# A change to a kernel

A Trainium2 kernel in raw Bass for eight cores. Each change is traced through the code before it is run; then its result is given, and at the end why.

## The inputs

From the reference program:

~~~python
kernel_name = 'mk_macaron_d1_jaxref_1024_28f417'
def setup_inputs(seed: int = 0):
    np.random.seed(seed)
    _w = jnp.asarray
    def _L0_attn_setup():
        import jax, jax.numpy as jnp
        import numpy as np
        D_MODEL = 1024
        NUM_HEADS = 16
        HEAD_DIM = D_MODEL // NUM_HEADS
        MAX_SEQ_LEN = 2048
        def _rope_tables(seq_len, head_dim):
            inv_freq = 1.0 / 10000.0 ** (jnp.arange(0, head_dim, 2, dtype=jnp.float32) / head_dim)
            pos = jnp.arange(seq_len, dtype=jnp.float32)
            freqs = jnp.einsum('i,j->ij', pos, inv_freq)
            return (jnp.cos(freqs), jnp.sin(freqs))
        def _apply_rope(x, cos_half, sin_half):
            x_even = x[..., ::2]
            x_odd = x[..., 1::2]
            rot_even = x_even * cos_half - x_odd * sin_half
            rot_odd = x_even * sin_half + x_odd * cos_half
            return jnp.stack([rot_even, rot_odd], axis=-1).reshape(x.shape)
        key = jax.random.key(seed)
        ks = jax.random.split(key, 9)
        B, S = (2, 2048)
        glorot = lambda k: jax.random.normal(k, (D_MODEL, D_MODEL), dtype=jnp.float32) * (1.0 / np.sqrt(D_MODEL))
        return {'x': jax.random.normal(ks[0], (B, S, D_MODEL), dtype=jnp.float32), 'wq': glorot(ks[1]), 'bq': jnp.zeros((D_MODEL,), jnp.float32), 'wk': glorot(ks[2]), 'bk': jnp.zeros((D_MODEL,), jnp.float32), 'wv': glorot(ks[3]), 'bv': jnp.zeros((D_MODEL,), jnp.float32), 'wo': glorot(ks[4]), 'bo': jnp.zeros((D_MODEL,), jnp.float32)}
    _L0_attn_in = _L0_attn_setup()
    def _L0_ffn_setup():
        import jax, jax.numpy as jnp
        import numpy as np
        NUM_EXPERTS = 8
        EXPERT_CAPACITY = 2.0
        DIM = 1024
        HIDDEN_DIM = 4096
        key = jax.random.key(seed)
        k_x, k_g, k_w1, k_w2 = jax.random.split(key, 4)
        n, t, d, f, e = (8, 1024, DIM, HIDDEN_DIM, NUM_EXPERTS)
        x = jax.random.normal(k_x, (n, t, d), dtype=jnp.float32)
        gate_w = jax.random.normal(k_g, (e, d), dtype=jnp.float32) * 0.02
        w1 = jax.random.normal(k_w1, (e, d, f), dtype=jnp.float32) * 0.02
        w2 = jax.random.normal(k_w2, (e, f, d), dtype=jnp.float32) * 0.02
        return {'x': x, 'gate_w': gate_w, 'w1': w1, 'w2': w2}
    _L0_ffn_in = _L0_ffn_setup()
    _d = {
        "L0_attn_x": _L0_attn_in["x"],
        "L0_attn_wq": _L0_attn_in["wq"],
        "L0_attn_bq": _L0_attn_in["bq"],
        "L0_attn_wk": _L0_attn_in["wk"],
        "L0_attn_bk": _L0_attn_in["bk"],
        "L0_attn_wv": _L0_attn_in["wv"],
        "L0_attn_bv": _L0_attn_in["bv"],
        "L0_attn_wo": _L0_attn_in["wo"],
        "L0_attn_bo": _L0_attn_in["bo"],
        "L0_ffn_gate_w": _L0_ffn_in["gate_w"],
        "L0_ffn_w1": _L0_ffn_in["w1"],
        "L0_ffn_w2": _L0_ffn_in["w2"],
    }
    _x0 = _d["L0_attn_x"]
    _d["L0_attn_x"] = jax.random.normal(jax.random.fold_in(jax.random.key(seed), 1), (8, 4096, 1024), dtype=_x0.dtype)
    del _x0
    return _d
~~~

## The kernel

This version passes the check below. Parts that the changes do not touch are left out, as marked.

~~~python
import numpy as np
from contextlib import ExitStack
from itertools import chain, count
import concourse.bass as bass
import concourse.mybir as mybir
from concourse.bass import IndirectOffsetOnAxis
from concourse.bass_utils import run_bass_kernel_spmd
F32 = mybir.dt.float32
BF16 = mybir.dt.bfloat16
U32 = mybir.dt.uint32
I32 = mybir.dt.int32
ALU = mybir.AluOpType
AF = mybir.ActivationFunctionType
AX = mybir.AxisListType.X
S_LEN, D, H, DH, E, FF = 4096, 1024, 16, 64, 8, 4096
NT = S_LEN // 128
# ... lines 17 to 19 left out
def host_consts():
# ... lines 21 to 30 left out
    for it in range(SEARCH):
# ... lines 32 to 34 left out
    tokval = np.zeros((128, NT, E, 2), np.float32)
    tokval[..., 0] = np.arange(NT)[None, :, None]
    tokval[..., 1] = np.arange(128)[:, None, None]
    c["tokval"] = tokval.reshape(128, NT * E * 2)
    c["sel4"] = np.repeat(np.eye(4, dtype=np.float32), 128, axis=1)
    c["eps"] = np.full((128, 1), 1e-5, np.float32)
# ... lines 41 to 46 left out
CONST_SPECS = {
    "ident": ([128, 128], F32, BF16), "identf": ([128, 128], F32, F32),
    "blk": ([128, 128], F32, BF16), "tri": ([128, 128], F32, BF16),
    "iota128": ([128, 128], F32, BF16), "iota8": ([128, 8], F32, BF16),
    "masks": ([128, 3 * SEARCH], U32, U32),
    "sel4": ([4, 512], F32, BF16), "eps": ([128, 1], F32, F32),
}
FFN_COUNTS = {
    "_ini": 128, "_tv": 16,
    "_ldx0": 128, "_ldx1": 128, "_ldx2": 128, "_ldx3": 128, "_xst0": 176, "_xst1": 176, "_xst2": 160,
    "_var": 32, "_sd": 32, "_xn": 32, "_trD": 32, "_trE": 32, "_gts": 32,
    "_sx": 1, "_ex": 1, "_pr": 1, "_prT": 1, "_cn": 15, "_ct": 15, "_rt": 1, "_of": 1, "_ps": 1, "_pT": 1,
    "_lA": 16, "_lM": 16, "_ls": 8, "_gat": 1024, "_xiD": 8, "_xiE": 8, "_xt": 896,
    "_hp": 256, "_gel": 256, "_yp": 128, "_yev": 128,
    "_sca0": 512, "_sca1": 512, "_sca2": 512, "_sca3": 512,
    "_w1l0": 352, "_w1l1": 352, "_w1l2": 336, "_w1l3": 336, "_w1l4": 336, "_w1l5": 336,
    "_w2A": 1024, "_w2B": 1024,
}
ATTN_SEMS = (
# ... lines 66 to 72 stand in the diff
    return 4 * (c + 1)
def first_step(gp):
    c, p = gp // 8, gp % 8
    return 16 * c * (c + 1) + p * pair_steps(c)
def stream(c):
    ca, co = c + 1, c - 1
    if c == 7:
        yield from (("apply", 22, 0), ("stats", 23, 0), ("pause", 0, 0), ("root", 23, 0), ("gate", 22, 0),
                    ("apply", 23, 0), ("pause", 0, 0), ("pause", 0, 0), ("gate", 23, 0))
    if c < 7:
        for j in range(4):
            t = {0: 4 * co - 2, 3: 4 * co}.get(j, -1)
            for part in range(6):
                if part == 0 and t >= 0:
                    yield "apply", t, 0
                yield "proj", 4 * ca + j, part
                if part == 0 and t >= 0:
                    yield "stats", t + 1, 0
                if part == 3 and t >= 0:
                    yield "root", t + 1, 0
                    yield "gate", t, 0
                if part == 5 and t >= 0:
                    yield "apply", t + 1, 0
                if j == 1 and part == 1 and co >= 1:
                    yield "gate", 4 * co - 1, 0
            if co >= 0 and j >= 2:
                t = 4 * co + 2 * (j - 2)
                yield "out", t, 0
                yield "out", t, 1
                yield "stats", t, 0
                yield "out", t + 1, 0
                yield "root", t, 0
# ... lines 105 to 125 stand in the diff
UNIT_TURN = [UNIT_BANK[:u].count(b) for u, b in enumerate(UNIT_BANK)]
def copies_on_scalar(c):
    return c <= 1
def sums_on_gpsimd(c):
    return c <= 0
PIECES = [sum(UNIT_PIECES.get(kind, 0) for kind, _i, _part in stream(c)) for c in range(8)]
AHEAD = [40, 40, 40, 40, 40, 40, 0, 0]
AHEAD_FIRST = 24
def fill_due(c, t):
    steps = 8 * pair_steps(c)
    first = sum(PIECES[:c]) + (AHEAD[c - 1] if c >= 1 else AHEAD_FIRST)
    last = sum(PIECES[:c + 1]) + AHEAD[c]
    begin = 3 * steps // 8 if c == 7 else 0
    length = steps - begin - (10 if c >= 6 else 0)
    early = 5 if c == 7 else 0
    if t < begin:
        return first + min(early, (t + 1) * early // (steps // 4))
    return first + max(early, min(last - first, early + (t + 1 - begin) * (last - first - early) // length))
# ... lines 144 to 147 left out
    for kind, i, part in stream(c):
# ... lines 149 to 154 left out
def build_program():
# ... lines 156 to 168 left out
    cdram["tokval"] = nc.dram_tensor("c_tokval", [128, NT * E * 2], F32, kind="ExternalInput").ap()
# ... lines 170 to 174 left out
    v_d = nc.dram_tensor("v_d", [8, 128, NT, 130], BF16, kind="Internal").ap()
# ... lines 176 to 178 left out
    def semaphores(stage, names):
        return {n: es.enter_context(nc.semaphore(stage + n)) for n in names}
    G = semaphores("", ("c_ld", "c_ldg", "wbf"))
    csb = {}
    for k, (sh, dt, sbdt) in CONST_SPECS.items():
        csb[k] = es.enter_context(nc.sbuf_tensor("s_" + k, sh, sbdt))
    csb["gateT"] = es.enter_context(nc.sbuf_tensor("s_gateT", [128, 64], BF16))
    def _(sync):
        for k, (sh, dt, sbdt) in CONST_SPECS.items():
            if sbdt == dt:
                sync.dma_start(out=csb[k][:], in_=cdram[k]).then_inc(G["c_ld"], 16)
    block.sync(_)
    def _(gp):
        for k, (sh, dt, sbdt) in CONST_SPECS.items():
            if sbdt != dt:
                gp.dma_start(out=csb[k][:], in_=cdram[k]).then_inc(G["c_ldg"], 16)
        gp.dma_start(out=csb["gateT"][:].rearrange("p (c e) -> p c e", c=8),
# ... lines 196 to 201 left out
    def emit_ffn(t, run, S, src, target, copy_in, fence, scored):
        ffn = ExitStack()
        sb = lambda name, sh, dt: ffn.enter_context(nc.sbuf_tensor(t + name, sh, dt))
# ... lines 205 to 225 left out
        vals4 = vals[:].rearrange("p (i e v) -> p i e v", i=NT, e=E)
        early = ExitStack()
        sbe = lambda name, sh, dt: early.enter_context(nc.sbuf_tensor(t + name, sh, dt))
# ... lines 229 to 231 left out
        bst = [sbe(f"_bst{i}", [128, 12], F32) for i in range(2)]
        mv = [sbe(f"_mv{i}", [128, 2], F32) for i in range(2)]
        sd = [sbe(f"_sd{i}", [128, 1], F32) for i in range(2)]
        rs = [sbe(f"_rs{i}", [128, 1], F32) for i in range(2)]
        mx = sbe("_mx", [128, NT], F32)
        sm = sbe("_sm", [128, NT], F32)
# ... lines 238 to 271 left out
        def _(sync):
            wait_stage(sync)
            for i in range(0 if scored else NT):
# ... lines 275 to 280 left out
            for k in range(NT if scored else NT - 4, NT):
# ... lines 282 to 295 left out
        def _(s):
            wait_stage(s)
            s.wait_ge(G["c_ld"], C_LD)
            for i in range(0 if scored else NT + 1):
                if i < NT:
                    s.wait_ge(S["_var"], at["_var"] + i + 1)
                    s.activation(out=sd[i % 2][:], in_=mv[i % 2][:, 1:2], func=AF.Sqrt, bias=csb["eps"][:]).then_inc(S["_sd"], 1)
# ... lines 303 to 309 left out
            s.activation(out=prob[:], in_=prob[:], func=AF.Exp).then_inc(S["_ex"], 1)
        block.scalar(_)
        def _(v):
# ... lines 313 to 318 left out
            for i in range(0 if scored else NT + 1):
                if i < NT:
                    v.wait_ge(S[f"_ldx{i % 4}"], at[f"_ldx{i % 4}"] + 16 * (i // 4 + 1))
                    v.bn_stats(out=bst[i % 2][:, 0:6], in_=xb[i % 4][:, 0:512])
                    v.bn_stats(out=bst[i % 2][:, 6:12], in_=xb[i % 4][:, 512:1024])
                    v.drain()
                    if i >= 2:
                        v.wait_ge(S["_sd"], at["_sd"] + i - 1)
                    v.bn_aggr(out=mv[i % 2][:], in_=bst[i % 2][:])
                    v.drain().then_inc(S["_var"], 1)
                if i >= 1:
                    k = i - 1
                    v.wait_ge(S["_sd"], at["_sd"] + k + 1)
                    v.reciprocal(out=rs[k % 2][:], in_=sd[k % 2][:])
# ... lines 333 to 336 left out
                    v.tensor_scalar(out=xnb[k % 3][:], in0=xb[k % 4][:], scalar1=mv[k % 2][:, 0:1], scalar2=rs[k % 2][:],
                                    op0=ALU.subtract, op1=ALU.mult)
                    v.drain().then_inc(S["_xn"], 1)
            if not scored:
                v.wait_ge(S["_gts"], at["_gts"] + NT)
# ... lines 342 to 345 left out
            v.tensor_tensor(out=pr3, in0=sc3, in1=mx[:].unsqueeze(2).to_broadcast([128, NT, E]), op=ALU.subtract)
# ... lines 347 to 350 left out
            v.reciprocal(out=mx[:], in_=sm[:])
            v.drain()
            v.tensor_tensor(out=pr3, in0=pr3, in1=mx[:].unsqueeze(2).to_broadcast([128, NT, E]), op=ALU.mult)
# ... lines 354 to 356 left out
            for it in range(SEARCH):
                told, tnew = thr[it % 2], thr[(it + 1) % 2]
                v.drain()
                v.tensor_tensor(out=cand[:], in0=told[:, 3:4].to_broadcast([128, 3]), in1=csb["masks"][:, 3 * it:3 * it + 3],
# ... lines 361 to 367 left out
                v.scalar_tensor_tensor(out=told[:].bitcast(F32)[:, 0:3], in0=count, scalar=CAP - 0.5, in1=cand[:].bitcast(F32),
                                       op0=ALU.is_ge, op1=ALU.mult)
# ... lines 370 to 379 left out
            v.tensor_scalar(out=low[:], in0=probT[:], scalar1=tau, scalar2=8192.0, op0=ALU.is_lt, op1=ALU.mult)
# ... lines 381 to 398 left out
            for m, r, c in ((gtm, sgt, 0), (eqm, seq, 2)):
                for hi in range(2):
                    half = slice(hi * 128, (hi + 1) * 128)
                    v.scalar_tensor_tensor(out=r[:, half], in0=r[:, half], scalar=ofc[:, c + hi:c + hi + 1], in1=m[:, half],
                                           op0=ALU.add, op1=ALU.mult)
# ... lines 404 to 409 left out
            v.tensor_copy(vals4[:, :, :, 0:2], tvs[:].rearrange("p (i e v) -> p i e v", i=NT, e=E))
            v.tensor_scalar(out=gp1[:], in0=prob[:], scalar1=0.5, scalar2=None, op0=ALU.mult)
# ... lines 412 to 437 left out
        def _(tn):
# ... lines 439 to 441 left out
            for i in range(0 if scored else NT + 1):
                if i < NT:
# ... lines 444 to 446 left out
                    for dc in range(8):
                        inst = tn.transpose(ln_tr[i % 2][:, dc * 128:(dc + 1) * 128], xnb[i % 3][:, dc * 128:(dc + 1) * 128], csb["ident"][:])
                    inst.then_inc(S["_trD"], 1)
                if i >= 1:
                    k = i - 1
                    tn.wait_ge(S["_trE"], at["_trE"] + k + 1)
                    for dc in range(8):
                        inst = tn.matmul(score[:, k * 8:(k + 1) * 8], xnT[k % 2][:, dc * 128:(dc + 1) * 128],
                                         csb["gateT"][:, dc * 8:(dc + 1) * 8], start=(dc == 0), stop=(dc == 7))
                    inst.then_inc(S["_gts"], 1)
            tn.wait_ge(S["_pr"], at["_pr"] + 1)
            for hi in range(2):
                inst = tn.transpose(tr_ps.ap()[:, hi * 128:(hi + 1) * 128], prob[:, hi * 128:(hi + 1) * 128], csb["identf"][:])
            inst.then_inc(S["_prT"], 1)
            for it in range(SEARCH):
                tn.wait_ge(S["_cn"], at["_cn"] + it + 1)
                tn.matmul(count, csb["blk"][:], cnt[:], start=True, stop=True).then_inc(S["_ct"], 1)
            tn.wait_ge(S["_rt"], at["_rt"] + 1)
            tn.matmul(offset[:, 0:4], csb["tri"][:], tot[:], start=True, stop=True)
            tn.matmul(offset[:, 4:8], csb["blk"][:], tot[:], start=True, stop=True).then_inc(S["_of"], 1)
            tn.wait_ge(S["_ps"], at["_ps"] + 1)
            for hi in range(2):
                inst = tn.transpose(tr_ps.ap()[:, hi * 128:(hi + 1) * 128], sgt[:, hi * 128:(hi + 1) * 128], csb["identf"][:])
            inst.then_inc(S["_pT"], 1)
        block.tensor(_)
        def _(gp):
# ... lines 473 to 476 left out
            def gather(e):
# ... lines 478 to 480 left out
                elif e >= 2:
# ... lines 482 to 485 left out
            def scatter(e, half, j):
                n = 16 * e + 8 * half + j
                gp.wait_ge(S["_yev"], at["_yev"] + n + 1)
                if half == 0 and j == 0:
# ... lines 490 to 492 left out
                    elif copy_in:
# ... lines 494 to 497 left out
            if not scored:
                gp.wait_ge(S["_xn"], at["_xn"] + NT)
# ... lines 500 to 504 left out
            for e in range(E):
                for m in range(10):
# ... lines 507 to 510 left out
                    elif m % 2 == 1:
# ... lines 512 to 519 left out
                for half in range(2):
                    for j in range(8):
# ... lines 522 to 524 left out
                        elif half == 0 and e >= 1 and j < 2:
# ... lines 526 to 528 left out
                        elif half == 1 and e + 1 < E:
                            load_w2(0, e + 1, j)
        block.gpsimd(_)
        def _(tn):
            def list_half(e, hf):
                tn.wait_ge(S["_lA"], at["_lA"] + 2 * e + hf + 1)
                for i16 in range(16):
                    i = 16 * hf + i16
                    inst = tn.matmul(listed, hotA[:, i16 * 128:(i16 + 1) * 128], hotB[:, i * 40:(i + 1) * 40], start=(i == 0), stop=(i == NT - 1))
                inst.then_inc(S["_lM"], 1)
            def turn(j):
                for dc in range(8):
                    inst = tn.transpose(xi_tr[j % 2][:, dc * 128:(dc + 1) * 128], xin_st[:, j * D + dc * 128:j * D + (dc + 1) * 128], csb["ident"][:])
# ... lines 542 to 592 left out
        def _(v):
            def make_list(e):
# ... lines 595 to 597 left out
                v.tensor_tensor(out=hot8[:].rearrange("p (i j) -> p i j", j=8), in0=je.to_broadcast([128, NT, 8]),
                                in1=csb["iota8"][:].unsqueeze(1).to_broadcast([128, NT, 8]), op=ALU.is_equal)
                v.drain()
                v.tensor_tensor(out=hotB[:].rearrange("p (i v j) -> p i v j", v=5, j=8),
                                in0=hot8[:].rearrange("p (i j) -> p i j", j=8).unsqueeze(2).to_broadcast([128, NT, 5, 8]),
                                in1=vals4[:, :, e, :].unsqueeze(3).to_broadcast([128, NT, 5, 8]), op=ALU.mult)
                for hf in range(2):
                    if hf == 1:
                        v.wait_ge(S["_lM"], at["_lM"] + 2 * e + 1)
                    v.tensor_tensor(out=hotA[:].rearrange("p (i q) -> p i q", q=128),
                                    in0=pe[:, 16 * hf:16 * hf + 16, :].to_broadcast([128, 16, 128]),
                                    in1=csb["iota128"][:].unsqueeze(1).to_broadcast([128, 16, 128]), op=ALU.is_equal)
# ... lines 610 to 613 left out
                v.scalar_tensor_tensor(out=idf[:], in0=lst[:, 0:8], scalar=128.0, in1=lst[:, 8:16], op0=ALU.mult, op1=ALU.add)
# ... lines 615 to 621 left out
                v.tensor_scalar(out=i2[:, :, 0], in0=idf[:], scalar1=2.0, scalar2=None, op0=ALU.mult)
                v.tensor_scalar(out=i2[:, :, 1], in0=idf[:], scalar1=2.0, scalar2=1.0, op0=ALU.mult, op1=ALU.add)
# ... lines 624 to 626 left out
            for e in range(E):
                if e + 1 < E:
                    make_list(e + 1)
                for half in range(2):
                    for j in range(8):
# ... lines 632 to 635 left out
                        v.tensor_scalar(out=ysb[n % 4][:], in0=y_ps[j % 2].ap()[:], scalar1=gts[e % 2][:, j:j + 1], scalar2=None,
                                        op0=ALU.mult).then_inc(S["_yev"], 1)
# ... lines 638 to 640 left out
    def emit_attn(t, fence, weights_free):
        att = ExitStack()
        sb = lambda name, sh, dt: att.enter_context(nc.sbuf_tensor(t + name, sh, dt))
        ps = lambda name, sh, dt: att.enter_context(nc.psum_tensor(t + name, sh, dt))
        S = semaphores(t, ATTN_SEMS)
# ... lines 646 to 648 left out
        w_sb = {m: sb("_" + m, [128, 8 * D], BF16) for m in ("wq", "wk", "wv", "wo")}
        brow = sb("_brow", [4, D], BF16)
        kbuf = [sb(f"_kb{i}", [128, S_LEN], BF16) for i in range(2)]
        vbuf = [sb(f"_vb{i}", [128, NT * 130], BF16) for i in range(2)]
# ... lines 653 to 659 left out
        cosb = [sb(f"_cos{i}", [128, 2 * 32], F32) for i in range(2)]
        sinb = [sb(f"_sin{i}", [128, 2 * 32], F32) for i in range(2)]
        nsin = sb("_nsin", [128, 32], F32)
        x2t = [sb(f"_x2t{i}", [128, D], F32) for i in range(2)]
        t1 = [sb("_t1", [128, 512], F32)[:], x2t[0][:, 0:512]]
        t2 = [sb("_t2", [128, 512], F32)[:], x2t[0][:, 512:1024]]
        qkb = [[sb(f"_rot{m}{i}", [128, D], BF16) for i in range(2)] for m in "qk"]
        P = [sb(f"_P{i}", [128, 1024], BF16) for i in range(NP)]
        oU = [sb(f"_oU{i}", [65, 512], F32) for i in range(4)]
        bc = sb("_bcr", [64, 1024], F32)
        R = [sb(f"_R{i}", [128, 8], F32) for i in range(2)]
        Rr = [sb(f"_Rr{i}", [128, 8], F32) for i in range(2)]
        xn2 = sb("_xn2", [128, D], BF16)
        xnT2 = sb("_xnT2", [128, D], BF16)
        bst = sb("_bst", [128, 12], F32)
        mv = sb("_mv", [128, 2], F32)
        nw = sb("_nw", [128, 5], F32)
        mv2 = sb("_mv2", [128, 2], F32)
# ... lines 678 to 683 stand in the diff
        o_ps = [ps(f"_o{i}", [128, 512], F32) for i in range(2)]
        ax_ps = [ps(f"_ax{i}", [128, 512], F32) for i in range(2)]
        banks = [ax_ps[0].ap(), ax_ps[1].ap()] + [s_ps[i // 2].ap()[:, i % 2 * 512:i % 2 * 512 + 512] for i in range(4)]
        def axf(u):
            return banks[UNIT_BANK[u]]
        def bank_free(u):
            return S[f"_axE{UNIT_BANK[u]}"]
        def load_kv(eng, gp):
            c, p, b = gp // 8, gp % 8, gp % 2
            if gp >= 2:
                eng.wait_ge(S["_pv"], first_step(gp - 1))
            if p == 0:
                for par in range(2):
                    eng.wait_ge(S[f"_ks{par}"], 32 * (c + 1))
                    eng.wait_ge(S[f"_vs{par}"], 32 * (c + 1))
            keys = 512 * (c + 1)
            eng.dma_start(out=kbuf[b][:, 0:keys], in_=kT_d[p][:, 0:keys]).then_inc(S[f"_kl{b}"], 16)
            eng.dma_start(out=vbuf[b][:, 0:4 * (c + 1) * 130], in_=v_d[p][:, 0:4 * (c + 1), :].rearrange("p t v -> p (t v)")).then_inc(S[f"_vl{b}"], 16)
        def _(sync):
# ... lines 703 to 707 left out
            def load_x(i):
                if i < NT:
# ... lines 710 to 712 left out
            def load_angles(k):
                if k < 16:
                    if k >= 2:
                        sync.wait_ge(S["_rp"], 8 * (k - 1))
# ... lines 717 to 723 left out
            def turn_x(i):
                if i < NT:
# ... lines 726 to 729 left out
            def turn_q(i):
                ca, j = i // 4, i % 4
                sync.wait_ge(S["_rp"], 4 * i + 2)
# ... lines 733 to 736 left out
            def turn_k(i):
                sync.wait_ge(S["_rp"], 4 * i + 4)
# ... lines 739 to 745 left out
            def load_x1(i):
                if i < 2:
                    sync.wait_ge(S["_rp"], 32)
                elif i in (28, 29, 30):
                    sync.wait_ge(S["_xn"], NT)
                else:
                    before = i - 2 if i < 28 else 26
                    sync.wait_ge(S["_n2"], before + 1)
                    sync.wait_ge(S[f"_xs{before % 2}"], 16 * (before // 2 + 1))
                sync.dma_start(out=x2s[i][:], in_=x_res[i * 128:(i + 1) * 128, :]).then_inc(S[x1_loaded[i][0]], 16)
            def store_x2(i):
                sync.wait_ge(S["_x2v"], 2 * (i + 1))
                sync.dma_start(out=out[i * 128:(i + 1) * 128, :], in_=x2s[i][:]).then_inc(S[f"_xs{i % 2}"], 16)
            def turn_x2(i):
                sync.wait_ge(S["_n2"], i + 1)
                if i < 28:
                    sync.wait_ge(S["_gs"], i)
                elif i < 30:
                    sync.wait_ge(S["_axD"], units_through(NT - 1))
                else:
                    sync.wait_ge(S[f"_ks{i % 2}"], 256)
                sync.dma_start_transpose(out=xnT2s[i][:].rearrange("p (c s) -> p c s", c=8), in_=xn2s[i][:]).then_inc(S[f"_nt{i % 2}"], 16)
                sync.dma_start(out=xn_sp[i * 128:(i + 1) * 128, :], in_=xn2s[i][:]).then_inc(S[f"_ns{i % 2}"], 16)
            def fill(c):
                if c == 7:
                    for i in (28, 29, 30):
                        load_x1(i)
                for kind, i, part in stream(c):
                    if kind == "proj":
                        if part == 0:
                            load_x(i + 3)
                            turn_x(i + 1)
                            if i % 4 >= 1:
                                store_v(i - 1)
                                store_k(i - 1)
                            if i % 2 == 1:
                                load_angles(i // 2 + 1)
                            if i in (8, 9):
                                load_x1(i - 8)
                        for p in range(9):
                            if (part, p) == (2, 4):
                                turn_q(i)
                            if (part, p) == (4, 6):
                                turn_k(i)
                            yield
                    elif kind == "out":
                        for p in range(9):
                            if i % 4 == 2 and (part, p) == (0, 5) and c < 7:
                                store_v(4 * c + 7)
                                store_k(4 * c + 7)
# ... lines 796 to 802 stand in the diff
                        elif i == 26:
                            load_x1(31)
                    elif kind in ("gate", "pause"):
                        yield
                if c < 1:
                    store_v(4 * c + 7)
                    store_k(4 * c + 7)
            def sums_out(gp):
                b = gp % 2
                for h in range(2):
                    sync.wait_ge(S["_oE"], 2 * gp + h + 1)
                    sync.dma_start(out=R[b][:, 4 * h:4 * h + 4], in_=oU[2 * b + h][64:65, :]).then_inc(S[f"_rS{b}"], 16)
            def shares_out(gp):
                sync.wait_ge(S["_rc"], gp + 1)
                sync.dma_start(out=rl_d[gp % 2].rearrange("h (p j) -> p h j", j=4),
                               in_=Rr[gp % 2][:].rearrange("p (h j) -> p h j", h=2)).then_inc(S[f"_rd{gp % 2}"], 16)
            def shares_back(gp):
                sync.wait_ge(S[f"_rd{gp % 2}"], 16 * (gp // 2 + 1))
# ... lines 821 to 832 left out
                    gp = 8 * c + p
                    for k in range(pair_steps(c)):
                        if k == 0 and gp >= 2:
                            shares_back(gp - 2)
                        if k == 1 and p < 7 and c == 7:
                            load_kv(sync, gp + 1)
                        if k == 2 and gp >= 1:
                            sums_out(gp - 1)
                        due = fill_due(c, p * pair_steps(c) + k) + 1
                        for done in range(done + 1, due + 1):
                            next(pieces, None)
                        if p == 7 and c < 7 and k == max(2, keys_ready(c) - 7 * pair_steps(c)):
                            load_kv(sync, gp + 1)
                        if k == pair_steps(c) - 1 and gp >= 1:
                            shares_out(gp - 1)
            for _x in pieces:
                pass
            shares_back(62)
# ... lines 851 to 856 stand in the diff
        def _(gp_):
            wait_stage(gp_)
            for r, m in enumerate(("bq", "bk", "bv", "bo")):
                gp_.dma_start(out=brow[r:r + 1, :], in_=bqkvo[m]).then_inc(S["_bl"], 16)
            zero = gp_.to_reg(0.0)
            def fill(c):
                for kind, i, part in stream(c):
                    for _p in range(8):
                        yield
                    m, half = part // 2, part % 2
                    if m < 2:
                        r = 4 * i + part
                        gp_.wait_ge(S["_rt"], r + 1)
                        if i >= 2 and half == 0:
                            gp_.wait_ge(S[f"_{'qk'[m]}t{i % 2}"], 16 * (i // 2))
                        gp_.tensor_tensor(out=qkb[m][i % 2][:, half * 512:(half + 1) * 512], in0=t1[r % 2], in1=t2[r % 2],
                                          op=ALU.add).then_inc(S["_rp"], 1)
                    yield
# ... lines 875 to 894 left out
        def _(s):
            wait_stage(s)
            units = count()
            def fill(c):
                for kind, i, part in stream(c):
# ... lines 900 to 911 left out
                    elif kind == "gate":
                        next(units)
                        yield
            s.wait_ge(S["_vone"], 1)
            for _x in fill(-1):
                pass
            pieces, done = chain.from_iterable(fill(c) for c in range(8) if copies_on_scalar(c)), 0
            for c in range(8):
                for p in range(8):
                    gp = 8 * c + p
                    for k in range(pair_steps(c)):
                        g = first_step(gp) + k
                        q0 = 128 * k if k < 4 else 0
                        s.wait_ge(S["_qk"], g + 1)
                        if g >= NP:
                            s.wait_ge(S["_pv"], g - NP + 1)
                        s.activation(out=P[g % NP][:].rearrange("p (h q) -> p h q", h=2)[:, :, q0:512],
                                     in_=s_ps[g % 2].ap().rearrange("p (h q) -> p h q", h=2)[:, :, q0:512],
                                     func=AF.Exp, scale=0.125).then_inc(S["_ex"], 1)
                        if k == 2 and p < 7 and c < 7:
                            load_kv(s, gp + 1)
# ... lines 933 to 938 stand in the diff
            units = count()
            def project(i, m, half):
                u = next(units)
                if UNIT_TURN[u] > 0:
                    tn.wait_ge(bank_free(u), UNIT_TURN[u])
                if i == 0 and half == 0:
                    tn.wait_ge(S["_" + m], 16)
                    tn.wait_ge(S["_bl"], 64)
                for dc in range(8):
                    tn.matmul(axf(u), xnT[i % 2][:, dc * 128:(dc + 1) * 128],
                              w_sb[m][:, dc * D + half * 512:dc * D + half * 512 + 512], start=(dc == 0), stop=False)
                    yield
                r = ("wq", "wk", "wv").index(m)
                tn.matmul(axf(u), csb["sel4"][:, r * 128:(r + 1) * 128], brow[:, half * 512:(half + 1) * 512],
                          start=False, stop=True).then_inc(S["_axD"], 1)
                yield
            def out_project(co, j, half):
                u = next(units)
                tn.wait_ge(bank_free(u), UNIT_TURN[u])
                if co == 0:
                    tn.wait_ge(S["_wo"], 16)
                for p in range(8):
                    tn.wait_ge(S["_nm"], 8 * co + p + 1)
                    tn.matmul(axf(u), OT[co % 2][:, p * 512 + j * 128:p * 512 + (j + 1) * 128],
                              w_sb["wo"][:, p * D + half * 512:p * D + half * 512 + 512], start=(p == 0), stop=False)
                    yield
                tn.matmul(axf(u), csb["sel4"][:, 3 * 128:4 * 128], brow[:, half * 512:(half + 1) * 512],
                          start=False, stop=True).then_inc(S["_axD"], 1)
                yield
            def gate(i):
                u = next(units)
                tn.wait_ge(bank_free(u), UNIT_TURN[u])
                tn.wait_ge(S[f"_nt{i % 2}"], 16 * (i // 2 + 1))
                for dc in range(8):
                    inst = tn.matmul(axf(u)[:, 0:8], xnT2s[i][:, dc * 128:(dc + 1) * 128], csb["gateT"][:, dc * 8:(dc + 1) * 8],
                                     start=(dc == 0), stop=(dc == 7))
                inst.then_inc(S["_axD"], 1)
                yield
            def fill(c):
                for kind, i, part in stream(c):
                    if kind == "proj":
                        if part == 0:
                            tn.wait_ge(S[f"_xt{i % 2}"], 16 * (i // 2 + 1))
                        yield from project(i, ("wq", "wk", "wv")[part // 2], part % 2)
                    elif kind == "out":
                        yield from out_project(i // 4, i % 4, part)
                    elif kind == "gate":
                        yield from gate(i)
                    elif kind == "pause":
                        yield
            def score(gp, k):
                c, p = gp // 8, gp % 8
                g = first_step(gp) + k
# ... lines 992 to 1030 left out
            for c in range(8):
                for p in range(8):
                    gp = 8 * c + p
                    for k in range(pair_steps(c)):
# ... lines 1035 to 1037 left out
                        elif k == 3:
                            weigh(gp, 0)
                        elif k < 2 and gp >= 1:
# ... lines 1041 to 1053 left out
        def _(v):
            wait_stage(v)
            units = count()
            def ln_stats(i):
                if i < NT:
                    v.wait_ge(S[f"_xl{i % 3}"], 16 * (i // 3 + 1))
                    v.bn_stats(out=bst[:, 0:6], in_=xb[i % 3][:, 0:512])
                    v.bn_stats(out=bst[:, 6:12], in_=xb[i % 3][:, 512:1024])
                    v.drain()
                    v.bn_aggr(out=mv[:], in_=bst[:])
                    v.drain()
            def root(mean_var, work):
                ve, half_ve, y, z, w = (work[:, k:k + 1] for k in range(5))
                v.tensor_scalar(out=ve, in0=mean_var[:, 1:2], scalar1=1e-5, scalar2=None, op0=ALU.add)
                v.drain()
                v.tensor_scalar(out=z.bitcast(I32), in0=ve.bitcast(I32), scalar1=1, scalar2=None, op0=ALU.logical_shift_right)
                v.tensor_scalar(out=half_ve, in0=ve, scalar1=-0.5, scalar2=None, op0=ALU.mult)
                v.drain()
                v.tensor_scalar(out=y.bitcast(I32), in0=z.bitcast(I32), scalar1=-1.0, scalar2=float(0x5f3759df), op0=ALU.mult, op1=ALU.add)
                for _r in range(3):
                    v.drain()
                    v.tensor_scalar(out=w, in0=y, scalar1=y, scalar2=half_ve, op0=ALU.mult, op1=ALU.mult)
                    v.drain()
                    v.tensor_scalar(out=y, in0=w, scalar1=1.5, scalar2=y, op0=ALU.add, op1=ALU.mult)
                v.drain()
            def ln_root(i):
                if i < NT:
                    root(mv, nw)
            def ln_apply(i):
                if i < NT:
                    if i >= 2:
                        v.wait_ge(S[f"_xt{i % 2}"], 16 * (i // 2))
                    v.tensor_scalar(out=xnb[i % 2][:], in0=xb[i % 3][:], scalar1=mv[:, 0:1], scalar2=nw[:, 2:3],
                                    op0=ALU.subtract, op1=ALU.mult).then_inc(S["_xn"], 1)
            def rotate(c, u, i, m, half):
                k, j = i // 2, i % 2
                if half == 0 and m == 0:
# ... lines 1091 to 1093 left out
                    v.tensor_scalar(out=nsin[:], in0=sinb[k % 2][:, j * 32:(j + 1) * 32], scalar1=-1.0, scalar2=None, op0=ALU.mult)
# ... lines 1095 to 1101 left out
                if sums_on_gpsimd(c) and r >= 2:
                    v.wait_ge(S["_rp"], r - 1)
                elif not sums_on_gpsimd(c) and r == 32:
                    v.wait_ge(S["_rp"], 32)
                v.wait_ge(S["_axD"], u + 1)
                v.tensor_tensor(out=t1[n].rearrange("p (h f) -> p h f", f=32), in0=axf(u).rearrange("p (h f) -> p h f", f=32),
                                in1=cos.to_broadcast([128, 16, 32]), op=ALU.mult)
                v.tensor_tensor(out=b[:, :, 0, :], in0=a[:, :, 1, :], in1=nsin[:].unsqueeze(1).to_broadcast([128, 8, 32]), op=ALU.mult)
                v.tensor_tensor(out=b[:, :, 1, :], in0=a[:, :, 0, :], in1=sin.to_broadcast([128, 8, 32]), op=ALU.mult).then_inc(bank_free(u), 1)
                v.drain().then_inc(S["_rt"], 1)
                if not sums_on_gpsimd(c):
                    if half == 0:
                        v.wait_ge(S[f"_{'qk'[m]}t{i % 2}"], 16 * (i // 2))
                    v.tensor_tensor(out=qkb[m][i % 2][:, half * 512:(half + 1) * 512], in0=t1[n], in1=t2[n],
                                    op=ALU.add).then_inc(S["_rp"], 1)
            def add_residual(i, half):
                u = next(units)
                v.wait_ge(S["_axD"], u + 1)
                if half == 0:
                    v.wait_ge(S[x1_loaded[i][0]], x1_loaded[i][1])
                x2 = x2s[i][:, half * 512:(half + 1) * 512]
# ... lines 1123 to 1141 stand in the diff
                v.tensor_copy(scores[:, i * 8:(i + 1) * 8], axf(u)[:, 0:8]).then_inc(bank_free(u), 1)
                v.drain().then_inc(S["_gs"], 1)
            def fill(c):
                for kind, i, part in stream(c):
                    if kind == "proj":
                        for _p in range(8):
                            yield
                        u = next(units)
                        if part < 4:
                            rotate(c, u, i, part // 2, part % 2)
                        elif not copies_on_scalar(c):
                            v.wait_ge(S["_axD"], u + 1)
                            v.wait_ge(S[f"_vs{i % 2}"], 16 * (i // 2))
                            v.tensor_copy(vst[i % 2][:].rearrange("p (h f) -> p h f", f=65)[:, 8 * (part - 4):8 * (part - 4) + 8, 0:64],
                                          axf(u).rearrange("p (h f) -> p h f", f=64)).then_inc(bank_free(u), 1)
                            v.drain().then_inc(S["_vr"], 1)
                        if part == 1:
                            ln_stats(i + 2)
                        elif part == 2:
                            ln_root(i + 2)
                        elif part == 4:
                            ln_apply(i + 2)
                        yield
                    elif kind == "out":
                        for _p in range(8):
                            yield
                        add_residual(i, part)
                        yield
                    elif kind == "stats":
                        ln2_stats(i)
                    elif kind == "root":
# ... lines 1173 to 1178 stand in the diff
                    elif kind == "pause":
                        yield
            def take(gp):
                v.wait_ge(S["_pv"], first_step(gp) + pair_steps(gp // 8))
                for h in range(2):
                    v.tensor_copy(oU[2 * (gp % 2) + h][:], o_ps[h].ap()[0:65, :]).then_inc(S["_oE"], 1)
            def invert(gp):
                v.wait_ge(S[f"_rS{gp % 2}"], 32 * (gp // 2 + 1))
                v.reciprocal(out=Rr[gp % 2][:], in_=R[gp % 2][:]).then_inc(S["_rc"], 1)
            def share(gp):
                c, p = gp // 8, gp % 8
                v.wait_ge(S["_bc"], 16 * (gp + 1))
                v.drain()
                for h in range(2):
                    inst = v.tensor_tensor(out=OT[c % 2][64 * h:64 * h + 64, p * 512:(p + 1) * 512], in0=oU[2 * (gp % 2) + h][0:64, :],
                                           in1=bc[:, h * 512:(h + 1) * 512], op=ALU.mult)
                inst.then_inc(S["_nm"], 1)
            for i in range(2):
# ... lines 1197 to 1205 left out
            pieces, done = chain.from_iterable(fill(c) for c in range(8)), 0
            for c in range(8):
                for p in range(8):
                    gp = 8 * c + p
                    for k in range(pair_steps(c)):
                        if k == 1 and gp >= 1:
                            take(gp - 1)
                        due = fill_due(c, p * pair_steps(c) + k)
                        for done in range(done + 1, due + 1):
                            next(pieces, None)
                        if k == pair_steps(c) - 1:
                            if gp >= 2:
                                share(gp - 2)
                                v.drain()
                            if gp >= 1:
                                invert(gp - 1)
            for _x in pieces:
# ... lines 1223 to 1230 stand in the diff
        block.vector(_)
        att.close()
        return [(S["_xs0"], 256), (S["_xs1"], 256), (S["_ns0"], 256), (S["_ns1"], 256), (S["_gs"], NT)]
    ffn_sems = semaphores("f", FFN_COUNTS)
    done1 = emit_ffn("a", 0, ffn_sems, x_in, x_res, True, [], False)
    done2 = emit_attn("c", done1, (ffn_sems["_yp"], 16 * E - 8))
    done3 = emit_ffn("b", 1, ffn_sems, out, out, False, done2, True)
    def _(sync):
        for sem, value in done3:
            sync.wait_ge(sem, value)
    block.sync(_)
    es.close()
    return nc
def make_in_maps(L0_attn_x, L0_attn_wq, L0_attn_bq, L0_attn_wk, L0_attn_bk,
                 L0_attn_wv, L0_attn_bv, L0_attn_wo, L0_attn_bo,
                 L0_ffn_gate_w, L0_ffn_w1, L0_ffn_w2):
    consts = host_consts()
# ... lines 1248 to 1275 left out
~~~

## The check

Each version is built for the chip and then run in the instruction-level simulator with its race detector on. The run must end, and the outputs must be finite and agree with the reference within bounds. A version can fail by a data race, a semaphore race, a deadlock, NaN or inf, wrong values, a read of memory that it has not written, or a refusal by the build. The simulator fills memory that was never written with NaN and refuses most reads of bytes that still belong to an earlier tile. The race detector takes semaphore waits and drains, with what follows from them, as order. Queue order serves between TensorE's matmuls and transposes, except in the row-tile case below; on another engine it does not order a compute instruction's write after an earlier compute instruction's read, whatever the distance. It also counts as data races, when nothing orders them, two engines on one PSUM bank and 32-partition quadrant, reads included; two matmuls from different row tiles of one tiling mode into one bank and quadrant; and two Pool instructions in which different Q7 cores both read or both write the same 16 partitions, the cores being counted from each operand's start partition. A wait on an engine's compute instruction covers its earlier compute instructions. Most reads of SBUF or PSUM bytes last written under another tensor's name are refused, padding included.

## Change 1, to the kernel above

~~~diff
--- before.py
+++ after.py
@@ -66,7 +66,7 @@
     "_wq", "_wk", "_wv", "_wo", "_bl", "_xl0", "_xl1", "_xl2", "_cs0", "_cs1", "_xn", "_axD",
     "_axE0", "_axE1", "_axE2", "_axE3", "_axE4", "_axE5", "_rt", "_vone", "_rp", "_vr", "_xt0", "_xt1", "_qt0", "_qt1", "_kt0", "_kt1", "_ks0", "_ks1", "_vs0", "_vs1", "_kl0", "_kl1", "_vl0", "_vl1",
     "_qk", "_ex", "_pv", "_mk", "_oE", "_rS0", "_rS1", "_rc", "_rd0", "_rd1", "_bc", "_nm",
-    "_xr0", "_xr1", "_x2v", "_xs0", "_xs1", "_n2", "_ns0", "_ns1", "_nt0", "_nt1", "_gs",
+    "_xr0", "_xr1", "_x2v", "_xs0", "_xs1", "_n2", "_ns0", "_ns1", "_nt0", "_nt1", "_gs", "_st", "_sd", "_rb",
 )
 NP = 4
 def pair_steps(c):
@@ -105,21 +105,28 @@
                 if j == 3:
                     yield "gate", t - 1, 0
                 yield "out", t + 1, 1
-    else:
-        for t in range(4 * co, 4 * co + 4):
+    elif c == 7:
+        for t in range(24, 28):
             yield "out", t, 0
-            if t > 4 * co:
-                yield "root", t - 1, 0
-                yield "apply", t - 1, 0
-            elif c == 8:
+            if t > 24:
                 yield "root", t - 1, 0
                 yield "apply", t - 1, 0
             yield "out", t, 1
             yield "stats", t, 0
-            if t > 4 * co or c == 8:
+            if t > 24:
                 yield "gate", t - 1, 0
-    if c == 8:
-        yield from (("root", 31, 0), ("apply", 31, 0), ("gate", 31, 0))
+    else:
+        for t in range(28, 32):
+            yield "out", t, 0
+            if t > 28:
+                yield "norm", t - 1, 0
+            yield "out", t, 1
+            yield "stats", t, 0
+            if t == 28:
+                yield "gate", 27, 0
+        yield "norm", 31, 0
+        for t in range(28, 32):
+            yield "gate", t, 0
 UNIT_PIECES = {"proj": 9, "out": 9, "gate": 1, "pause": 1}
 UNITS = [event for c in range(-1, 9) for event in stream(c) if event[0] in ("proj", "out", "gate")]
 UNIT_BANK = [u % 6 if u < 24 else u % 2 for u in range(len(UNITS))]
@@ -678,6 +685,7 @@
         nw2 = sb("_nw2", [128, 5], F32)
         x2s = [x2t[i % 2] for i in range(28)] + [xb[0], xb[1], xb[2], x2t[0]]
         x1_loaded = [(f"_xr{i % 2}", 16 * (i // 2 + 1)) for i in range(28)] + [("_xl0", 192), ("_xl1", 192), ("_xl2", 176), ("_xr0", 240)]
+        late = t1[0]
         xn2s = [xn2] * 28 + [xnb[0], xnb[1], qkb[0][0], qkb[0][1]]
         xnT2s = [xnT2] * 28 + [xnT[0], xnT[1], kst[0], kst[1]]
         s_ps = [ps(f"_s{i}", [128, 1024], F32) for i in range(2)]
@@ -796,7 +804,7 @@
                             yield
                         if part == 1:
                             store_x2(i)
-                    elif kind == "apply":
+                    elif kind in ("apply", "norm"):
                         turn_x2(i)
                         if i + 2 < 28:
                             load_x1(i + 2)
@@ -851,6 +859,7 @@
             sums_out(63)
             shares_out(63)
             shares_back(63)
+            turn_x2(27)
             for _x in fill(8):
                 pass
         block.sync(_)
@@ -933,6 +942,19 @@
                         due = fill_due(c, p * pair_steps(c) + k)
                         for done in range(done + 1, due + 1):
                             next(pieces, None)
+            s.wait_ge(S["_rp"], 4 * NT)
+            s.activation(out=late[:, 20:21], in_=csb["eps"][:], func=AF.Sqrt)
+            for k in range(5):
+                if k < 4:
+                    s.wait_ge(S["_st"], k + 1)
+                    s.activation(out=late[:, 8 + k:9 + k], in_=late[:, 2 * k + 1:2 * k + 2], func=AF.Sqrt, bias=csb["eps"][:]).then_inc(S["_sd"], 1)
+                if k >= 1:
+                    i = 27 + k
+                    s.wait_ge(S["_rb"], k)
+                    s.wait_ge(S[f"_{'xq'[i // 30]}t{i % 2}"], 256)
+                    s.activation(out=xn2s[i][:], in_=x2s[i][:], func=AF.Identity, scale=late[:, 11 + k:12 + k],
+                                 bias=late[:, 15 + k:16 + k]).then_inc(S["_n2"], 1)
+            s.activation(out=late[:, 21:22], in_=csb["eps"][:], func=AF.Exp)
         block.scalar(_)
         def _(tn):
             wait_stage(tn)
@@ -1123,19 +1145,29 @@
                 v.tensor_tensor(out=x2, in0=x2, in1=axf(u), op=ALU.add).then_inc(bank_free(u), 1)
                 v.drain().then_inc(S["_x2v"], 1)
             def ln2_stats(i):
+                into = mv2[:] if i < 28 else late[:, 2 * (i - 28):2 * (i - 28) + 2]
                 v.bn_stats(out=bst[:, 0:6], in_=x2s[i][:, 0:512])
                 v.bn_stats(out=bst[:, 6:12], in_=x2s[i][:, 512:1024])
                 v.drain()
-                v.bn_aggr(out=mv2[:], in_=bst[:])
-                v.drain()
+                v.bn_aggr(out=into, in_=bst[:])
+                if i < 28:
+                    v.drain()
+                else:
+                    v.drain().then_inc(S["_st"], 1)
             def ln2_apply(i):
-                if 1 <= i < 28:
+                if i >= 1:
                     v.wait_ge(S[f"_nt{(i - 1) % 2}"], 16 * ((i - 1) // 2 + 1))
                     v.wait_ge(S[f"_ns{(i - 1) % 2}"], 16 * ((i - 1) // 2 + 1))
-                elif i >= 28:
-                    v.wait_ge(S[f"_{'xq'[i // 30]}t{i % 2}"], 256)
                 v.tensor_scalar(out=xn2s[i][:], in0=x2s[i][:], scalar1=mv2[:, 0:1], scalar2=nw2[:, 2:3],
                                 op0=ALU.subtract, op1=ALU.mult).then_inc(S["_n2"], 1)
+            def ln2_scale(i):
+                k = i - 28
+                v.wait_ge(S["_sd"], k + 1)
+                v.reciprocal(out=late[:, 12 + k:13 + k], in_=late[:, 8 + k:9 + k])
+                v.drain()
+                v.tensor_scalar(out=late[:, 16 + k:17 + k], in0=late[:, 2 * k:2 * k + 1], scalar1=-1.0, scalar2=late[:, 12 + k:13 + k],
+                                op0=ALU.mult, op1=ALU.mult)
+                v.drain().then_inc(S["_rb"], 1)
             def take_scores(i):
                 u = next(units)
                 v.wait_ge(S["_axD"], u + 1)
@@ -1173,6 +1205,8 @@
                         root(mv2, nw2)
                     elif kind == "apply":
                         ln2_apply(i)
+                    elif kind == "norm":
+                        ln2_scale(i)
                     elif kind == "gate":
                         take_scores(i)
                         yield
@@ -1223,8 +1257,9 @@
                 pass
             take(63)
             share(62)
-            v.drain()
+            root(mv2, nw2)
             invert(63)
+            ln2_apply(27)
             share(63)
             for _x in fill(8):
                 pass
~~~

### Trace

1. Hunks in order.
 - ATTN_SEMS gains `_st`, `_sd`, `_rb`.
 - `stream`: c == 7 keeps tiles 24..27. c == 8 uses "norm" instead of root and apply, drops root/apply 27, and moves gates 28..31 behind all the output units.
 - `late = t1[0]`: a name for the `_t1` tensor, F32, 512 columns.
 - Sync: "norm" calls `turn_x2`; `turn_x2(27)` stands before `fill(8)`.
 - Scalar: a tail with Sqrt, the Identity writes of `xn2s[28..31]`, and an unsignalled Exp into `late[:, 21:22]`.
 - Vector: the stats of 28..31 go to `late`; `ln2_scale` is new; `ln2_apply` loses its i >= 28 arm.
 - Vector tail: `root(mv2, nw2)` replaces a drain, and `ln2_apply(27)` follows `invert(63)`.

2. Do the units still agree between engines? stream(7) had co = 6, so range(24, 28) gives the same events, and PIECES[7] is unchanged. stream(8) now gives out28.0, out28.1, gate27, out29.0, out29.1, out30.0, out30.1, out31.0, out31.1, gate28, gate29, gate30, gate31. The unit count is as before, 8 outs and 5 gates. Tensor `fill` ignores "norm", and vector takes units only in "proj", "out" and "gate", so both walk the same numbers. Banks come from UNITS, built from the same generator.

3. Columns of `late`. Stats fill 2k and 2k+1 (0..7), Sqrt results 8..11, reciprocals 12..15, biases 16..19, dummies 20 and 21. Scalar at k=1 reads `late[:, 12:13]` and `late[:, 16:17]`, which `ln2_scale(28)` writes. At k=4 it reads 15 and 19, written by `ln2_scale(31)`. The values are rstd and -mean*rstd, so Identity gives (x-mean)*rstd. All operands are F32 per-partition columns in SBUF, legal as scale, bias or pointer scalars.

4. Is `_t1` free by then? Rotations increment `_rp` four times per tile, 128 in all, and the scalar tail first waits `_rp` >= 4*NT = 128. Vector reads t1[0] last at r = 127 in its own add. Many `v.drain()` calls lie between that and `ln2_stats(28)`. `x2t[0]` aliases t1[1] and t2[1], not t1[0]. No overlap remains.

5. Can the new scalar/vector handshake stall? Vector: stats28 gives `_st` 1; norm28 waits `_sd` 1, given by scalar at k=0. Scalar at k=1 waits `_st` 2 (stats29, after norm28), then `_rb` 1, already given. Norm29 needs `_sd` 2, norm30 needs `_sd` 3. At k=3 `_st` 4 comes from stats31, which needs norm30 done, and `_sd` 3 was given at k=2. Norm31 needs `_sd` 4, given at k=3; k=4 then has `_rb` 4. The chain ends.

6. Sync in the tail. `turn_x2(27)` waits `_n2` >= 28 and `_gs` >= 27. Gate 26 is in stream(7), drained on vector before `take(63)`. `invert(63)` needs `_rS1`, sent by `sums_out(63)` before `turn_x2(27)`. `ln2_apply(27)` waits `_nt0` and `_ns0` >= 224, from `turn_x2(26)` in sync's stream(7). No cycle.

7. `_n2` now has two writers. Vector's 28th increment is by `ln2_apply(27)`; scalar's first comes after `_rb` >= 1, which vector gives on a drain following that apply. So 29..32 come strictly after 28. The writes to xnb and qkb wait for `_xt0/_xt1/_qt0/_qt1` >= 256, that is, all 16 transposes of each parity. That closes.

8. The moved gates change when `_nt0` is waited for. `turn_x2(28)` issues the transpose that takes `_nt0` from 224 to 240; `turn_x2(30)` issues the one that takes it to 256. Tensor's `gate(28)` does `tn.wait_ge(S[f"_nt{i % 2}"], 16 * (i // 2 + 1))`, so 240. Is transpose 28 known complete before transpose 30 is issued?
 - `turn_x2(30)` waits `_n2` >= 31 and `_ks0` >= 256.
 - `_n2` = 31 comes from scalar's Identity at k=3, behind `_st` 4, `_rb` 3 and `_qt0` 256.
 - `_rb` 3 comes from `ln2_scale(30)`, behind `_sd` 3 and out31.0.
 - `_st` 4 comes from stats31, behind out31.1. The output units wait on a bank, `_nm`, and vector's residual loads.
 - Between turn 28 and turn 30, sync issues stores and `turn_x2(29)`, whose waits are `_x2v`, `_n2` and `_axD`.
 None of these is `_nt0` >= 240.

9. Did something supply that order before? In the old stream, gate 28 stood after stats29, ahead of out30.0. Vector's `take_scores(28)` therefore waited for tensor's `gate(28)`, which had waited `_nt0` >= 240, before vector ran `ln2_apply(30)` and gave `_n2` 31. Moving the gates after norm31 removed that chain. `ln2_apply`'s waits on `_nt` never covered i >= 28 either.

10. Does queue order help? Both transposes are issued from sync, but the Trainium skill's page DMA: Bandwidth & Descriptors says completion is not FIFO per issuing engine, and that two DMAs in flight sharing a semaphore can satisfy the earlier threshold with the later one's partial counts. So `gate(28)`'s wait for 240 can be met by a mix of increments from turns 28 and 30. The same holds on `_nt1`: turn 29 (240) and turn 31 (256), with `gate(29)` waiting 240. That is a semaphore race.

11. Pairs 26/28 and 27/29 for comparison. `ln2_apply(27)` waits `_nt0` 224 before scalar can start 28. Gate 27 is taken by vector before norm28, so `_nt1` 224 is confirmed before turn 29. Only 28/30 and 29/31 are loose. `_ns0`, `_ns1` and `_xs0`, `_xs1` are then waited only at their final 256, all increments included.

12. The last Exp into `late[:, 21:22]` has no increment, and the returned fence does not cover it. The next stage reuses these bytes. Whether another engine or a DMA touches them before stage b's `_ex` depends on allocation lines left out, so this is only a possible data race, and a later one.

13. Weighing: arithmetic, operands, units and progress hold. The finding is the semaphore order of `_nt0` and `_nt1` after gates 28..31 were deferred, present on every schedule because no wait orders the two transposes. It lies in the attention tail, before any stage-b reuse. The forecast is a semaphore race, with a data race over the unsignalled Exp second.

Verdict before the run: it fails with a semaphore race (chance of passing: 14 in 100).

### Result

The version failed with a semaphore race.

~~~text
SemaphoreRace: SP (I-14214) increments semaphore 207:c_nt0 from 240 to 256 and is not ordered after PE (I-29123)'s wait for it >= 240, which can be met by SP (I-14202) (incremented it to 240) and also by this update: on hardware the wait may pass after either.
~~~

## Trying a fix

Steps 8 to 10 found it: SP's 256 on `c_nt0` is `turn_x2(30)`, its 240 `turn_x2(28)`, PE's wait `gate(28)`. `turn_x2` must await 240 itself, which also covers `_nt1`; waiting for gates would undo the deferral. Step 12's unsignalled `Exp` needs a later signalled instruction.

~~~diff
--- before.py
+++ after.py
@@ -773,4 +773,5 @@
                 else:
                     sync.wait_ge(S[f"_ks{i % 2}"], 256)
+                    sync.wait_ge(S[f"_nt{i % 2}"], 16 * (i // 2))
                 sync.dma_start_transpose(out=xnT2s[i][:].rearrange("p (c s) -> p c s", c=8), in_=xn2s[i][:]).then_inc(S[f"_nt{i % 2}"], 16)
                 sync.dma_start(out=xn_sp[i * 128:(i + 1) * 128, :], in_=xn2s[i][:]).then_inc(S[f"_ns{i % 2}"], 16)
@@ -949,4 +950,6 @@
                     s.wait_ge(S["_st"], k + 1)
                     s.activation(out=late[:, 8 + k:9 + k], in_=late[:, 2 * k + 1:2 * k + 2], func=AF.Sqrt, bias=csb["eps"][:]).then_inc(S["_sd"], 1)
+                else:
+                    s.activation(out=late[:, 21:22], in_=csb["eps"][:], func=AF.Exp)
                 if k >= 1:
                     i = 27 + k
@@ -955,5 +958,4 @@
                     s.activation(out=xn2s[i][:], in_=x2s[i][:], func=AF.Identity, scale=late[:, 11 + k:12 + k],
                                  bias=late[:, 15 + k:16 + k]).then_inc(S["_n2"], 1)
-            s.activation(out=late[:, 21:22], in_=csb["eps"][:], func=AF.Exp)
         block.scalar(_)
         def _(tn):
~~~

For tiles 30 and 31 the wait is 16 * 15 = 240, so each last transpose follows the increments that gates 28 and 29 count. Those transposes are already issued, so no cycle arises. The `Exp` now precedes the last `Identity`, whose `_n2` leads through `turn_x2(31)` to the fence on `_ns1`. A fault in stage b's reuse of bytes, resting on lines left out, is the remaining risk, judged small. Chance of passing: 85 in 100.

The patched version passed the check.

The wait cures the fault in the simulator (not run on a chip). Turn 30 and the stores queued behind it are now issued only once transpose 28 has landed, and turn 31 only once transpose 29 has. "waiting for gates would undo the deferral" is false: gates 28 to 31 could stay behind `norm` 31, with only turns 30 and 31 and the stores behind them held back (not run), so it is also false that `turn_x2` "must await 240 itself". That the `Exp` "needs" a later signalled instruction is a guess at left-out lines; no run tested that hunk alone.

## Why change 1 failed

An increment that a wait did not count is safe when ordered after the wait, or after the increments that the wait counted. The second suffices here. The Trainium skill's page DMA: Bandwidth & Descriptors gives the reason: later partial counts can fill an earlier threshold. Before the change, vector's `take_scores(28)` gave the first order. Without either, a chip could run `gate(28)` on an `xnT[0]` not fully landed (not run).

The trace in hindsight. The forecast of the trace was right. Steps 8 and 9 decided it, and step 10 supplied the rule. The message confirms the 28/30 pair; step 11's pair 29/31 on `_nt1` has the same shape and the patched version covers it too, but no message names it. Step 12's suspicion of the `Exp` rested on left-out allocation lines. The patched version moves that line, so its pass does not show whether the old place was a race. Steps 5 and 6 found that the handshake and the tail cannot stall, and the pass agrees with them in the simulator.

To carry over. When consumers are deferred past later producers, check for every semaphore the deferred waits use that the next increment is still ordered after the earlier threshold's wait, or after the increments that this wait counts; the old consumer may have been the only link.
